# A change to a kernel

A Trainium2 kernel in raw Bass. Each change is traced through the code before it is run; then its result is given, and at the end why.

## The inputs

The reference program's inputs, by name, type and shape:

~~~text
x: float32 [4, 32, 128, 128]
L0_conv_filters: float32 [24, 2, 15, 15]
L0_conv_w1: float32 [32, 768]
L0_conv_b1: float32 [32]
L1_conv_weight: float32 [32, 32, 5, 5]
L2_conv_w1: float32 [32, 128]
L2_conv_b1: float32 [128]
L2_conv_w2: float32 [128, 288]
L2_conv_b2: float32 [288]
L3_conv_weights1: float32 [32, 32, 16, 16]
~~~

## The kernel

This version passes the check below. Parts that the changes do not touch are left out, as marked.

~~~python
import math
from contextlib import ExitStack
import numpy as np
import concourse.bass as bass
from concourse import mybir
from concourse.alu_op_type import AluOpType as ALU
F32 = mybir.dt.float32
F16 = mybir.dt.float16
ACT = mybir.ActivationFunctionType
AX = mybir.AxisListType
ABSMAX = bass.bass_isa.ReduceOp.absmax
B, C, H, W = 4, 32, 128, 128
P = 128
HR, WR = H // 2, W // 2
NPIX = HR * WR
SO = 24
KF = 15
M0 = 4 * SO
TINY = 1e-30
EPS = 1e-5
PADW = WR + 8
ROW = 2 * PADW
# ... lines 23 to 28 left out
NG = B * NQ
SLOTS = 4
# ... lines 31 to 45 stand in the diff
    with es:
        def sb(name, shape, dt=F32, stack=es):
            return stack.enter_context(nc.sbuf_tensor(name, shape, dt))
        def sem(name):
            return es.enter_context(nc.semaphore(name))
        X = sb("X", [P, B * NPIX])
        cst = sb("cst", [P, CONST_COLS])
        yscale = sb("yscale", [P, 1])
        lwh = sb("lwh", [P, K1, P], F16)
        lwl = sb("lwl", [P, K1, P], F16)
        lscale = sb("lscale", [P, 1])
        bst = sb("bst", [P, B * NCH, 6])
        mv = sb("mv", [P, B, 2])
        mom = sb("mom", [P, B, 2])
        red = sb("red", [P, B, 2])
        var = sb("var", [P, B])
        std = sb("std", [P, B])
        rstd = sb("rstd", [P, B])
        shift = sb("shift", [P, B])
# ... lines 65 to 70 left out
        wmax = sb("wmax", [P, 2])
        wall = sb("wall", [P, 2])
        wrec = sb("wrec", [P, 2])
        wload = sb("wload", [P, NPAIR * 3 * P])
# ... lines 75 to 79 left out
        fws = sb("fws", [P, 4, M0], F32, s0)
        fwh = sb("fwh", [P, 4, M0], F16, s0)
        fwl = sb("fwl", [P, 4, M0], F16, s0)
        w1h = sb("w1h", [P, NPAIR, 3, P], F16, s0)
        w1l = sb("w1l", [P, NPAIR, 3, P], F16, s0)
        w1x = sb("w1x", [P, 2, 2, P], F16, s0)
        HL = sb("HL", [P, HR, 2, PADW], F16, s0)
# ... lines 87 to 93 left out
        t32 = sb("t32", [P, NPIX], F32, s1)
        PH = sb("PH", [P, 2, 2, PR1, PC1], F16, s1)
# ... lines 96 to 105 stand in the diff
        krec = sb("krec", [P, 1], F32, s2)
        kscale = sb("kscale", [P, B], F32, s2)
        W2 = sb("W2", [P, K2 * 4, C], F32, s2)
        W2h = sb("W2h", [P, 2, K2, P], F16, s2)
        W2l = sb("W2l", [P, 2, K2, P], F16, s2)
# ... lines 111 to 116 left out
        G = sb("G", [P, 2, B * C], F32, s3)
        XX = sb("XX", [P, 2, B, 2, C], F32, s3)
        WW = sb("WW", [P, 2, C, 2, C], F32, s3)
        R = sb("R", [P, 2, B, C], F32, s3)
        LL = sb("LL", [P, 4, B, 4, C], F32, s3)
# ... lines 122 to 126 left out
        pc = es.enter_context(nc.psum_tensor("pc", [P, 4, CHUNK], F32))
        py = es.enter_context(nc.psum_tensor("py", [P, 2, CHUNK], F32))
        pn = es.enter_context(nc.psum_tensor("pn", [P, CHUNK], F32))
# ... lines 130 to 135 stand in the diff
        const_in = sem("const_in")
        xt_in = [sem(f"xt_in{b}") for b in range(B)]
        fw_in = sem("fw_in")
        w1_in = sem("w1_in")
# ... lines 140 to 145 left out
        frow_ready = sem("frow_ready")
        fcol_ready = sem("fcol_ready")
# ... lines 148 to 153 stand in the diff
        patch_in = [sem(f"patch_in{i}") for i in range(SLOTS)]
        conv_done = sem("conv_done")
# ... lines 156 to 172 left out
        x1_done = sem("x1_done")
        norm_ready = sem("norm_ready")
# ... lines 175 to 182 stand in the diff
        hid_ready = sem("hid_ready")
        k_sum = sem("k_sum")
        kmax_ready = sem("kmax_ready")
        kall_ready = sem("kall_ready")
# ... lines 187 to 201 left out
        inv_out = sem("inv_out")
# ... lines 203 to 219 stand in the diff
                    plane = 2 * pr + pcol
# ... lines 221 to 223 left out
                    sp.dma_start(planes_ap[:, plane, 0:top], flat[:, 0:top]).then_inc(zeros_out, 16)
                    sp.dma_start(planes_ap[:, plane, end:PLANE], flat[:, 0:PLANE - end]).then_inc(zeros_out, 16)
            sp.wait_ge(zeros_out, 16 * 8)
            sp.wait_ge(w1_split, 1)
            sp.dma_start(wload[:, 0:K1 * P], lw).then_inc(lw_in, 16)
            for b in range(B):
                sp.wait_ge(planes_out, (b + 1) * 64)
                with sp.Fori(0, NQ) as q:
                    with sp.Fori(0, CQ) as cq:
                        for s in range(SLOTS):
                            sp.wait_ge(conv_done, q * STEPS + cq * BODY
                                       + (b * NQ * STEPS + 3 * (s // 2 - 1) + AHEAD))
                            for plane in range(4):
# ... lines 237 to 240 left out
                                sp.dma_start(dst, src).then_inc(patch_in[s], 16)
            sp.wait_ge(y_out, 1 + NG)
            for b in range(B):
                if b >= 2:
                    sp.wait_ge(x1_done, b - 1)
                sp.dma_start(xin[:, b % 2, :], xn[:, b * NPIX:(b + 1) * NPIX]).then_inc(xn_in[b % 2], 16)
# ... lines 247 to 253 stand in the diff
            for s in range(4):
                sp.dma_start(bas[:, s, :], basis[s]).then_inc(bas_in[s], 16)
            for s in range(2):
                sp.dma_start(ibas[:, s, :, :], ibasis[s]).then_inc(ibas_in[s], 16)
            with sp.Fori(1, TT // 4) as t4:
                for s in range(4):
                    sp.wait_ge(spec_tile, 4 * t4 + (s - 3))
# ... lines 261 to 271 left out
        def _(gp):
            steps = [0]
            def link(ins):
                steps[0] += 1
                ins.then_inc(p_chain, 1)
                gp.wait_ge(p_chain, steps[0])
            nc.gpsimd.memset(HL[:, :, :, :], 0.0).then_inc(zeros_set, 1)
            nc.gpsimd.memset(zero16[:, :], 0.0)
# ... lines 280 to 287 stand in the diff
                hi = HL[:, :, 0, 4:4 + WR]
                lo = HL[:, :, 1, 4:4 + WR]
                if b == 0:
# ... lines 291 to 296 stand in the diff
                    link(nc.gpsimd.tensor_tensor(lo, xb3, hi, ALU.subtract))
                for a in range(2):
                    for e in range(2):
                        plane = 2 * (1 - a) + (1 - e)
                        at = (3 + a) * ROW - (1 - e)
                        g = 2 * a + e
# ... lines 303 to 315 stand in the diff
                n = WL[:, kt, 1, :].rearrange("p (o i) -> p o i", i=C)
                link(nc.gpsimd.tensor_tensor(WW[:, kt, :, 0, :], a, n, ALU.add))
                link(nc.gpsimd.tensor_tensor(WW[:, kt, :, 1, :], a, n, ALU.subtract))
            nc.gpsimd.tensor_scalar(WW[:, :, :, :, :].rearrange("p k o t i -> p (k o t i)"),
                                    WW[:, :, :, :, :].rearrange("p k o t i -> p (k o t i)"),
                                    0.5, None, ALU.mult).then_inc(ww_ready, 1)
            gp.wait_ge(ww_ready, 1)
            gp.wait_ge(XX_ready, 2)
            for b in range(B):
                nc.gpsimd.tensor_tensor(
                    prod[:, b, :, :], WW[:, 1, :, :, :].rearrange("p o t i -> p o (t i)"),
                    XX[:, 1, b, :, :].rearrange("p t i -> p (t i)").unsqueeze(1).broadcast_to([P, C, 2 * C]),
                    ALU.mult).then_inc(prod_ready, 1)
        @block.scalar
        def _(act):
# ... lines 331 to 337 stand in the diff
                                     ACT.Square).then_inc(square_done, 1)
                act.wait_ge(power_done, t + 1)
                nc.scalar.activation(mag[:, k % 2, :], power[:, k % 2, :], ACT.Sqrt).then_inc(mag_done, 1)
            def group_out(g):
                act.wait_ge(y_ready, g + 1)
                nc.scalar.activation(X[:, bass.ds(g * (2 * CHUNK), 2 * CHUNK)],
                                     py[:, :, :].rearrange("p h n -> p (h n)"), ACT.Identity,
                                     bias=cc("b1"), scale=yscale[:, 0:1]).then_inc(y_out, 1)
# ... lines 346 to 380 stand in the diff
                    act.wait_ge(xT_done, 2 * t2 + (s + 1 + 2))
                    nc.scalar.activation(xT[:, s, :], py[:, s, :], ACT.Identity).then_inc(xT_out, 1)
        @block.vector
        def _(ve):
            steps = [0]
            def link(ins):
                steps[0] += 1
                ins.then_inc(v_chain, 1)
                ve.wait_ge(v_chain, steps[0])
            def batch_stats(b):
                for i in range(NCH):
                    last = nc.vector.bn_stats(bst[:, i, :], X[:, b * NPIX + i * CHUNK:b * NPIX + (i + 1) * CHUNK])
                link(last)
            def aggregate(to, n):
                for i in range(n):
                    last = nc.vector.bn_aggr(to[:, i, :], bst[:, i * NCH:(i + 1) * NCH, :].rearrange("p n s -> p (n s)"))
                link(last)
            def moments_of(mv, n):
# ... lines 399 to 414 stand in the diff
                    ins.then_inc(done, 1)
# ... lines 416 to 429 stand in the diff
            for i in range(4):
                last = nc.vector.tensor_copy(frow[0:1, i * SO:(i + 1) * SO], fall[0:1, :])
            link(last)
            for j in range(2):
# ... lines 434 to 436 left out
                last = nc.vector.tensor_copy(frows[0:1, 2, 64 + j * 32:96 + j * 32], frow[0:1, 0:32])
            last.then_inc(frow_ready, 1)
            link(nc.vector.tensor_tensor(
                fws[:, :, :].rearrange("p g (x s) -> p (g x) s", s=SO),
                fws[:, :, :].rearrange("p g (x s) -> p (g x) s", s=SO),
# ... lines 442 to 448 stand in the diff
            ve.wait_ge(zeros_out, 16 * 8)
            link(nc.vector.tensor_copy(HL[:, :, 0, 4:4 + WR], xb3))
            nc.vector.tensor_tensor(HL[:, :, 1, 4:4 + WR], xb3, HL[:, :, 0, 4:4 + WR], ALU.subtract).then_inc(staged, 1)
            ve.wait_ge(fcol_ready, 1)
            link(nc.vector.tensor_copy(fcol[:, :], pw[:, 0:3]))
            ve.wait_ge(w1_in, 16)
            w1s = wload[:, :].rearrange("p (n t m) -> p n t m", n=NPAIR, t=3)
            for i in range(3):
                last = nc.vector.tensor_scalar(w1s[:, :, i, :], w1s[:, :, i, :], fcol[:, i:i + 1], None, ALU.mult)
            link(last)
            nc.vector.tensor_reduce(wmax[:, 0:1], wload[:, :], AX.X, ALU.max,
# ... lines 460 to 474 stand in the diff
                    pair = k // 3
                    ve.wait_ge(w1x_free, g * NPAIR + cq * 2 + (pair + 1))
                    for i, wt in enumerate((w1h, w1l)):
                        nc.vector.tensor_copy(w1x[:, pair, i, :],
                                              wt[:, bass.ds(cq * 2 + pair, 1), 2, :].rearrange("p o m -> p (o m)")
                                              ).then_inc(w1x_ready, 1)
                ve.wait_ge(square_done, t + 1)
                nc.vector.tensor_tensor(power[:, k % 2, :], sq[:, k % 2, 0, :], sq[:, k % 2, 1, :],
                                        ALU.add).then_inc(power_done, 1)
                ve.wait_ge(mag_done, t + 1)
                nc.vector.tensor_copy(mhl[:, k % 3, 0, :], mag[:, k % 2, :]).then_inc(mag_hi, 1)
                ve.wait_ge(mag_hi, t + 1)
                nc.vector.tensor_tensor(mhl[:, k % 3, 1, :], mag[:, k % 2, :], mhl[:, k % 3, 0, :],
                                        ALU.subtract).then_inc(maghl_done, 1)
            def group_stats(g):
                ve.wait_ge(y_out, g + 2)
                for i in range(2):
# ... lines 492 to 521 stand in the diff
                xb = X[:, b * NPIX:(b + 1) * NPIX]
                nc.vector.tensor_tensor(xb, xb, xin[:, b % 2, :], ALU.add).then_inc(x1_done, 1)
# ... lines 524 to 561 stand in the diff
                link(nc.vector.tensor_copy(rows[:, :, HR + 2, 1:1 + WR], rows[:, :, 2, 1:1 + WR]))
                nc.vector.tensor_copy(rows[:, :, :, 0], rows[:, :, :, 1])
# ... lines 564 to 566 left out
                nc.vector.tensor_copy(rows[:, :, :, WR + 2], rows[:, :, :, 2]).then_inc(padded, 1)
            def filters(k):
                b = JOBS[k][1]
                if b == 0:
                    ve.wait_ge(v_in, 32)
# ... lines 572 to 587 stand in the diff
                    W2[:, :, :], kk[:, :].unsqueeze(2).broadcast_to([P, 4 * K2, C]),
                    cc("chan").unsqueeze(1).broadcast_to([P, 4 * K2, C]), ALU.mult))
# ... lines 590 to 592 left out
                nc.vector.tensor_tensor(W2l[:, b % 2, :, :].rearrange("p s m -> p (s m)"), flat, fh,
                                        ALU.subtract).then_inc(filters_ready, 1)
# ... lines 595 to 615 stand in the diff
            finish_norm(LASTJOB, B)
            with ve.Fori(0, TT // 2) as t2:
                for s in range(2):
                    ve.wait_ge(xT_done, 2 * t2 + (s + 1))
                    for b in range(B):
                        last = nc.vector.tensor_scalar(xg[:, s, b, :], X[:, bass.ds(t2 * (2 * P) + (b * NPIX + s * P), P)],
# ... lines 622 to 665 left out
            for n in range(NCH):
                for b in range(B):
                    i = n * B + b
                    ve.wait_ge(inv_done, i + 1)
                    xc = X[:, b * NPIX + n * CHUNK:b * NPIX + (n + 1) * CHUNK]
                    nc.vector.tensor_tensor(xc, xc, pc[:, i % 4, :], ALU.add).then_inc(inv_out, 1)
# ... lines 672 to 697 stand in the diff
                slot = [(2 * pair + j) % SLOTS for j in range(2)]
# ... lines 699 to 730 left out
            def zeros(to, start, stop):
                return nc.tensor.matmul(to, zero16[:, :], zero16[:, :].unsqueeze(1).broadcast_to([P, 4, P]),
                                        start=start, stop=stop)
            def step(g, cq, s, ahead=True):
                if ahead:
                    pe.wait_ge(square_done, g * STEPS + cq * BODY + (s + 1))
                    conv(s + 2, g * CQ + cq + (s + 2) // BODY)
                mix(g, cq, s)
# ... lines 739 to 742 left out
            def close_sum():
                for h in range(2):
                    last = zeros(py[:, h, :], False, True)
# ... lines 746 to 751 stand in the diff
                    for s in range(BODY):
                        step(g, cq, s)
# ... lines 754 to 756 left out
            with pe.Fori(0, CQ - 1) as cq:
                for s in range(BODY):
                    step(g, cq, s)
# ... lines 760 to 790 stand in the diff
                    pe.wait_ge(v_in, 32)
# ... lines 792 to 810 stand in the diff
                pe.wait_ge(xg_ready, t + 1)
                for b in range(B):
                    last = nc.tensor.transpose(py[:, s % 2, b * P:(b + 1) * P], xg[:, s % 2, b, :], cc("ident"))
                last.then_inc(xT_done, 1)
# ... lines 815 to 842 left out
            for n in range(NCH):
                pe.wait_ge(ibas_in[n % 2], 16 * (n // 2 + 1))
                for b in range(B):
# ... lines 846 to 848 left out
                    for m in range(4):
                        last = nc.tensor.matmul(pc[:, i % 4, :], LL[:, m, b, :, :].rearrange("p g o -> p (g o)"),
# ... lines 851 to 858 stand in the diff
        at += n
    return where, at
CONST_AT, CONST_COLS = _const_columns()
def _shape_constants():
    p = np.arange(P)
    chan, ph = p % C, p // C
    parts = {}
# ... lines 866 to 870 left out
    m = np.arange(MODES * MODES)
    minus = (-(m // MODES)) % MODES * MODES + (-(m % MODES)) % MODES
# ... lines 873 to 884 stand in the diff
    parts["taps"] = taps.reshape(P, -1)
    k1, k2 = (m // MODES).reshape(2, P), (m % MODES).reshape(2, P)
    for name, f in (("cosw", np.cos), ("sinw", np.sin)):
        table = [[f(2 * math.pi * (k1[kt] * (g // 2) + k2[kt] * (g % 2)) / H) / H for g in range(4)] for kt in range(2)]
        parts[name] = np.array(table).transpose(2, 0, 1).reshape(P, 8)
# ... lines 890 to 914 left out
def _mix(w):
    one = np.zeros((C, 4, SO, 4, C), w.dtype)
    for g in range(4):
        one[:, g, :, g, :] = w.reshape(C, C, SO).transpose(1, 2, 0)
    rows = one.reshape(NPAIR, 2, M0, P).transpose(1, 2, 0, 3)
# ... lines 920 to 922 left out
    out[:64, :, 2] = rows[:, 64:].reshape(64, NPAIR, P)
# ... lines 924 to 938 stand in the diff
def _modes(w):
    n = np.roll(np.flip(w, (-2, -1)), (1, 1), (-2, -1))
    return [np.ascontiguousarray(v.transpose(2, 3, 1, 0)).reshape(2, P, C * C) for v in (w, n)]
def kernel(x, L0_conv_filters, L0_conv_w1, L0_conv_b1, L1_conv_weight, L2_conv_w1, L2_conv_b1, L2_conv_w2,
# ... lines 943 to 945 left out
    x = np.asarray(x)
# ... lines 947 to 953 stand in the diff
    basis, ibasis = _bases()
    w3, w3n = _modes(np.asarray(L3_conv_weights1))
    arrays = {
        "xt": _phases(x.transpose(0, 1, 3, 2)),
        "xn": _phases(x),
        "fw": _filters(np.asarray(L0_conv_filters)),
# ... lines 960 to 967 stand in the diff
        "basis": basis,
# ... lines 969 to 978 left out
~~~

## The check

Each version is built for the chip and then run in the instruction-level simulator with its race detector on. The run must end, and the outputs must be finite and agree with the reference within bounds. A version can fail by a data race, a semaphore race, a deadlock, NaN or inf, wrong values, a read of memory that it has not written, or a refusal by the build. The simulator fills memory that was never written with NaN and refuses most reads of bytes that still belong to an earlier tile.

## Change 1, to the kernel above

~~~diff
--- before.py
+++ after.py
@@ -31,15 +31,18 @@
 CQ = C // SLOTS
 CHUNK = 512
 NCH = NPIX // CHUNK
-K1 = 16
-K2 = 9
+K1 = 9
+K2 = 6
+TAPS = 9
+TILES = {1: [(i, 7) for i in range(0, 63, 7)] + [(63, 2)],
+         2: [(i, 8) for i in range(0, 64, 8)] + [(64, 1)]}
 PR1, PC1 = HR + 3, WR + 4
 MODES = 16
 NPAIR = C // 2
 STEPS = 3 * NPAIR
 BODY = 3 * SLOTS // 2
 AHEAD = BODY
-BANKS = 4
+FREE = 10
 TT = NPIX // P
 def build(nc, xt, xn, fw, w1, lw, v1, v2, w3, w3n, const, basis, ibasis, out):
     es = ExitStack()
@@ -96,10 +99,10 @@
         s1.close()
         s2 = ExitStack()
         v1s = sb("v1s", [C, P], F32, s2)
-        v2s = sb("v2s", [P, K2, P], F32, s2)
+        v2s = sb("v2s", [P, TAPS, P], F32, s2)
         hid = sb("hid", [P, 1], F32, s2)
         pool = sb("pool", [P, 2], F32, s2)
-        k9 = sb("k9", [P, K2], F32, s2)
+        k9 = sb("k9", [P, TAPS], F32, s2)
         kk = sb("kk", [P, K2 * 4], F32, s2)
         kmax = sb("kmax", [P, 1], F32, s2)
         kall = sb("kall", [P, 1], F32, s2)
@@ -130,6 +133,8 @@
         pw = es.enter_context(nc.psum_tensor("pw", [P, CHUNK], F32))
         planes = nc.dram_tensor("planes", [P, 4, PLANE], F16)
         planes_ap = planes.ap()
+        def bank(i):
+            return pc[:, i % 4, :] if i < 8 else py[:, i - 8, :]
         def cc(name):
             at, n = CONST_AT[name]
             return cst[:, at:at + n]
@@ -148,6 +153,8 @@
         fw_split = sem("fw_split")
         wmax_ready = sem("wmax_ready")
         wall_ready = sem("wall_ready")
+        wrec_ready = sem("wrec_ready")
+        w1_hi = sem("w1_hi")
         w1_split = sem("w1_split")
         lw_split = sem("lw_split")
         staged = sem("staged")
@@ -175,8 +182,10 @@
         border_clear = sem("border_clear")
         hi_done = sem("hi_done")
         padded = sem("padded")
-        chunk_done = sem("chunk_done")
-        chunk_out = sem("chunk_out")
+        tile_done = sem("tile_done")
+        tile_out = sem("tile_out")
+        lo_done = sem("lo_done")
+        lw_scale = sem("lw_scale")
         v_in = sem("v_in")
         pool_ready = sem("pool_ready")
         hid_sum = sem("hid_sum")
@@ -203,17 +212,19 @@
         saved = sem("saved")
         v_chain = sem("v_chain")
         p_chain = sem("p_chain")
-        LASTJOB = 2 + 2 * B
+        JOB1 = 3
+        LASTJOB = JOB1 + 2 * B
         JOBS = [(1, b) for b in range(B)] + [(2, b) for b in range(B)]
+        TILES_BEFORE = [sum(len(TILES[layer]) for layer, _ in JOBS[:k]) for k in range(2 * B + 1)]
         block = es.enter_context(nc.Block())
         @block.sync
         def _(sp):
+            sp.dma_start(fws[:, :, :].rearrange("p g m -> p (g m)"), fw).then_inc(fw_in, 16)
+            sp.dma_start(X[:, 0:NPIX], xt[:, 0:NPIX]).then_inc(xt_in[0], 16)
             sp.dma_start(cst[:, :], const).then_inc(const_in, 16)
-            sp.dma_start(fws[:, :, :].rearrange("p g m -> p (g m)"), fw).then_inc(fw_in, 16)
-            for b in range(B):
+            sp.dma_start(wload[:, :], w1).then_inc(w1_in, 16)
+            for b in range(1, B):
                 sp.dma_start(X[:, b * NPIX:(b + 1) * NPIX], xt[:, b * NPIX:(b + 1) * NPIX]).then_inc(xt_in[b], 16)
-                if b == 0:
-                    sp.dma_start(wload[:, :], w1).then_inc(w1_in, 16)
             sp.wait_ge(zeros_set, 1)
             for pr in range(2):
                 for pcol in range(2):
@@ -247,7 +258,7 @@
             sp.wait_ge(x1_done, B)
             sp.dma_start(v1s[:, :], v1).then_inc(v_in, 16)
             sp.dma_start(v2s[:, :, :].rearrange("p t m -> p (t m)"), v2).then_inc(v_in, 16)
-            sp.wait_ge(chunk_out, BANKS + 2 * B * NCH)
+            sp.wait_ge(tile_out, FREE + TILES_BEFORE[2 * B])
             for kt in range(2):
                 sp.dma_start(WL[:, kt, 0, :], w3[kt]).then_inc(w3_in, 16)
                 sp.dma_start(WL[:, kt, 1, :], w3n[kt]).then_inc(w3_in, 16)
@@ -280,8 +291,9 @@
             nc.gpsimd.memset(zero32[:, :], 0.0).then_inc(zeros_set, 1)
             gp.wait_ge(fmax_ready, 1)
             nc.gpsimd.partition_all_reduce(fall[:, :], fmax[:, :], P, ABSMAX).then_inc(fall_ready, 1)
-            gp.wait_ge(wmax_ready, 1)
-            nc.gpsimd.partition_all_reduce(wall[:, 0:1], wmax[:, 0:1], P, ABSMAX).then_inc(wall_ready, 1)
+            for i in range(2):
+                gp.wait_ge(wmax_ready, i + 1)
+                nc.gpsimd.partition_all_reduce(wall[:, i:i + 1], wmax[:, i:i + 1], P, ABSMAX).then_inc(wall_ready, 1)
             for b in range(B):
                 xb = X[:, b * NPIX:(b + 1) * NPIX]
                 xb3 = xb.rearrange("p (r w) -> p r w", w=WR)
@@ -291,6 +303,7 @@
                     gp.wait_ge(staged, 1)
                     gp.wait_ge(zeros_out, 16 * 8)
                 else:
+                    gp.wait_ge(norm_ready, 1)
                     link(nc.gpsimd.tensor_scalar(xb, xb, rstd[:, b:b + 1], shift[:, b:b + 1], ALU.mult, ALU.add))
                     gp.wait_ge(planes_out, 64 * b)
                     link(nc.gpsimd.tensor_copy(hi, xb3))
@@ -303,13 +316,29 @@
                         gp.dma_start(planes_ap[b * C:(b + 1) * C, plane, at:at + IMG_RUN],
                                      HL[32 * g:32 * g + 32, :, :, :].rearrange("p r h w -> p (r h w)")
                                      ).then_inc(planes_out, 16)
-            gp.wait_ge(wmax_ready, 2)
-            nc.gpsimd.partition_all_reduce(wall[:, 1:2], wmax[:, 1:2], P, ABSMAX).then_inc(wall_ready, 1)
+            gp.wait_ge(lw_scale, 1)
+            wl = wload[:, 0:K1 * P]
+            flat_h = lwh[:, :, :].rearrange("p s m -> p (s m)")
+            link(nc.gpsimd.tensor_scalar(wl, wl, wrec[:, 1:2], None, ALU.mult))
+            link(nc.gpsimd.tensor_copy(flat_h, wl))
+            nc.gpsimd.tensor_tensor(lwl[:, :, :].rearrange("p s m -> p (s m)"), wl, flat_h,
+                                    ALU.subtract).then_inc(lw_split, 1)
             gp.wait_ge(y_out, 1 + NG)
             nc.gpsimd.memset(PH[:, :, :, :, :].rearrange("p k h r w -> p (k h r w)"), 0.0).then_inc(border_clear, 1)
-            for b in range(B):
-                gp.wait_ge(kmax_ready, b + 1)
-                nc.gpsimd.partition_all_reduce(kall[:, :], kmax[:, :], P, ABSMAX).then_inc(kall_ready, 1)
+            def low_part(k):
+                layer, b = JOBS[k]
+                s = k % 2
+                gp.wait_ge(hi_done, 2 * (k + 1))
+                gp.wait_ge(border_clear, 1)
+                ins = nc.gpsimd.tensor_tensor(PH[:, s, 1, 1:1 + HR, 1:1 + WR],
+                                              t32[:, :].rearrange("p (r w) -> p r w", w=WR),
+                                              PH[:, s, 0, 1:1 + HR, 1:1 + WR], ALU.subtract)
+                ins.then_inc(lo_done, 1)
+            for k in range(2 * B):
+                if k >= B:
+                    gp.wait_ge(kmax_ready, k - B + 1)
+                    nc.gpsimd.partition_all_reduce(kall[:, :], kmax[:, :], P, ABSMAX).then_inc(kall_ready, 1)
+                low_part(k)
             gp.wait_ge(w3_in, 64)
             for kt in range(2):
                 a = WL[:, kt, 0, :].rearrange("p (o i) -> p o i", i=C)
@@ -331,7 +360,11 @@
             def root(j, n):
                 act.wait_ge(var_ready, j + 1)
                 nc.scalar.activation(std[:, 0:n], var[:, 0:n], ACT.Sqrt).then_inc(std_ready, 1)
-            root(0, B)
+            root(0, 1)
+            act.wait_ge(wrec_ready, 1)
+            nc.scalar.activation(w1h[:, :, :, :].rearrange("p n t m -> p (n t m)"), wload[:, :], ACT.Identity,
+                                 scale=wrec[:, 0:1]).then_inc(w1_hi, 1)
+            root(1, B - 1)
             def step(t, k, n=None):
                 act.wait_ge(conv_done, t + (1 + AHEAD))
                 nc.scalar.activation(sq[:, k % 2, :, :], pc[:, 2 * (k % 2):2 * (k % 2) + 2, :],
@@ -346,35 +379,38 @@
             act.wait_ge(const_in, 16)
             act.wait_ge(w1_split, 1)
             step(0, 0)
-            step(1, 1)
             with act.Fori(0, NG - 1) as g:
                 with act.Fori(0, CQ) as cq:
                     for s in range(BODY):
-                        step(g * STEPS + cq * BODY + (s + 2), s + 2)
+                        step(g * STEPS + cq * BODY + (s + 1), s + 1)
                 group_out(g)
             g = NG - 1
             with act.Fori(0, CQ - 1) as cq:
                 for s in range(BODY):
-                    step(cq * BODY + (g * STEPS + s + 2), s + 2)
-            for s in range(BODY - 2):
-                step(g * STEPS + (CQ - 1) * BODY + s + 2, s + 2)
+                    step(cq * BODY + (g * STEPS + s + 1), s + 1)
+            for s in range(BODY - 1):
+                step(g * STEPS + (CQ - 1) * BODY + s + 1, s + 1)
             group_out(g)
-            root(1, B)
-            act.wait_ge(norm_ready, 1)
+            root(2, B)
+            act.wait_ge(norm_ready, 2)
             for b in range(B):
                 xb = X[:, b * NPIX:(b + 1) * NPIX]
                 nc.scalar.activation(xb, xb, ACT.Identity, bias=shift[:, b:b + 1],
                                      scale=rstd[:, b:b + 1]).then_inc(in_done, 1)
             for k, (layer, b) in enumerate(JOBS):
-                root(2 + k, 1)
-                act.wait_ge(norm_ready, 2 + k)
+                root(JOB1 + k, 1)
+                act.wait_ge(norm_ready, 3 + k)
                 if k < 2:
                     act.wait_ge(border_clear, 1)
                 else:
-                    act.wait_ge(chunk_done, NCH * (k - 1))
-                nc.scalar.activation(PH[:, k % 2, 0, 1:1 + HR, 1:1 + WR],
-                                     X[:, b * NPIX:(b + 1) * NPIX].rearrange("p (r w) -> p r w", w=WR),
+                    act.wait_ge(tile_done, TILES_BEFORE[k - 1])
+                if k >= 1:
+                    act.wait_ge(lo_done, k)
+                xb = X[:, b * NPIX:(b + 1) * NPIX]
+                nc.scalar.activation(PH[:, k % 2, 0, 1:1 + HR, 1:1 + WR], xb.rearrange("p (r w) -> p r w", w=WR),
                                      ACT.Identity, bias=shift[:, 0:1], scale=rstd[:, 0:1]).then_inc(hi_done, 1)
+                nc.scalar.activation(t32[:, :], xb, ACT.Identity, bias=shift[:, 0:1],
+                                     scale=rstd[:, 0:1]).then_inc(hi_done, 1)
             root(LASTJOB, B)
             with act.Fori(0, TT // 2) as t2:
                 for s in range(2):
@@ -399,16 +435,16 @@
                 nc.vector.tensor_copy(mom[:, 0:n, 0], mv[:, 0:n, 0])
                 link(nc.vector.tensor_tensor(mom[:, 0:n, 1], mv[:, 0:n, 0], mv[:, 0:n, 0], ALU.mult))
                 nc.vector.tensor_tensor(mom[:, 0:n, 1], mom[:, 0:n, 1], mv[:, 0:n, 1], ALU.add).then_inc(moments, 1)
-            def finish_norm(j, n, done=None):
+            def finish_norm(j, n, done=None, first=0):
+                r, sh = rstd[:, first:first + n], shift[:, first:first + n]
                 ve.wait_ge(group_sums, j + 1)
                 link(nc.vector.tensor_copy(red[:, 0:n, :].rearrange("p n s -> p (n s)"), pn[:, 0:2 * n]))
                 link(nc.vector.tensor_tensor(var[:, 0:n], red[:, 0:n, 0], red[:, 0:n, 0], ALU.mult))
                 link(nc.vector.tensor_tensor(var[:, 0:n], red[:, 0:n, 1], var[:, 0:n], ALU.subtract))
                 nc.vector.tensor_scalar(var[:, 0:n], var[:, 0:n], 0.0, EPS, ALU.max, ALU.add).then_inc(var_ready, 1)
                 ve.wait_ge(std_ready, j + 1)
-                link(nc.vector.reciprocal(rstd[:, 0:n], std[:, 0:n]))
-                ins = nc.vector.scalar_tensor_tensor(shift[:, 0:n], red[:, 0:n, 0], -1.0, rstd[:, 0:n],
-                                                     ALU.mult, ALU.mult)
+                link(nc.vector.reciprocal(r, std[:, 0:n]))
+                ins = nc.vector.scalar_tensor_tensor(sh, red[:, 0:n, 0], -1.0, r, ALU.mult, ALU.mult)
                 if done is None:
                     link(ins)
                 else:
@@ -416,14 +452,10 @@
             ve.wait_ge(fw_in, 16)
             nc.vector.tensor_reduce(fmax[:, :], fws[:, :, :].rearrange("p g (x s) -> p s (g x)", s=SO),
                                     AX.X, ALU.max, apply_absolute_value=True).then_inc(fmax_ready, 1)
-            for b in range(B):
-                ve.wait_ge(xt_in[b], 16)
-                for i in range(NCH):
-                    last = nc.vector.bn_stats(bst[:, b * NCH + i, :],
-                                              X[:, b * NPIX + i * CHUNK:b * NPIX + (i + 1) * CHUNK])
-            link(last)
-            aggregate(mv, B)
-            moments_of(mv, B)
+            ve.wait_ge(xt_in[0], 16)
+            batch_stats(0)
+            aggregate(mv, 1)
+            moments_of(mv, 1)
             ve.wait_ge(fall_ready, 1)
             link(nc.vector.tensor_scalar(fall[:, :], fall[:, :], TINY, None, ALU.max))
             link(nc.vector.reciprocal(frec[:, :], fall[:, :]))
@@ -442,7 +474,7 @@
                 frec[:, :].unsqueeze(1).broadcast_to([P, 16, SO]), ALU.mult))
             link(nc.vector.tensor_copy(fwh[:, :, :], fws[:, :, :]))
             nc.vector.tensor_tensor(fwl[:, :, :], fws[:, :, :], fwh[:, :, :], ALU.subtract).then_inc(fw_split, 1)
-            finish_norm(0, B)
+            finish_norm(0, 1)
             xb = X[:, 0:NPIX]
             xb3 = xb.rearrange("p (r w) -> p r w", w=WR)
             link(nc.vector.tensor_scalar(xb, xb, rstd[:, 0:1], shift[:, 0:1], ALU.mult, ALU.add))
@@ -460,15 +492,27 @@
                                     apply_absolute_value=True).then_inc(wmax_ready, 1)
             ve.wait_ge(wall_ready, 1)
             link(nc.vector.tensor_scalar(yscale[:, :], wall[:, 0:1], TINY, None, ALU.max))
-            link(nc.vector.reciprocal(wrec[:, 0:1], yscale[:, :]))
-            link(nc.vector.tensor_scalar(wload[:, :], wload[:, :], wrec[:, 0:1], None, ALU.mult))
-            flat_h = w1h[:, :, :, :].rearrange("p n t m -> p (n t m)")
-            link(nc.vector.tensor_copy(flat_h, wload[:, :]))
-            nc.vector.tensor_tensor(w1l[:, :, :, :].rearrange("p n t m -> p (n t m)"), wload[:, :], flat_h,
-                                    ALU.subtract).then_inc(w1_split, 1)
+            nc.vector.reciprocal(wrec[:, 0:1], yscale[:, :]).then_inc(wrec_ready, 1)
+            for b in range(1, B):
+                ve.wait_ge(xt_in[b], 16)
+                for i in range(NCH):
+                    last = nc.vector.bn_stats(bst[:, (b - 1) * NCH + i, :],
+                                              X[:, b * NPIX + i * CHUNK:b * NPIX + (i + 1) * CHUNK])
+                if b == 1:
+                    ve.wait_ge(w1_hi, 1)
+                    nc.vector.scalar_tensor_tensor(w1l[:, :, :, :].rearrange("p n t m -> p (n t m)"), wload[:, :],
+                                                   wrec[:, 0:1], w1h[:, :, :, :].rearrange("p n t m -> p (n t m)"),
+                                                   ALU.mult, ALU.subtract).then_inc(w1_split, 1)
+            link(last)
+            aggregate(mv, B - 1)
+            moments_of(mv, B - 1)
+            finish_norm(1, B - 1, norm_ready, first=1)
             ve.wait_ge(lw_in, 16)
-            wl = wload[:, 0:K1 * P]
-            nc.vector.tensor_reduce(wmax[:, 1:2], wl, AX.X, ALU.max, apply_absolute_value=True).then_inc(wmax_ready, 1)
+            nc.vector.tensor_reduce(wmax[:, 1:2], wload[:, 0:K1 * P], AX.X, ALU.max,
+                                    apply_absolute_value=True).then_inc(wmax_ready, 1)
+            ve.wait_ge(wall_ready, 2)
+            link(nc.vector.tensor_scalar(lscale[:, :], wall[:, 1:2], TINY, None, ALU.max))
+            nc.vector.reciprocal(wrec[:, 1:2], lscale[:, :]).then_inc(lw_scale, 1)
             def step(g, cq, k):
                 t = g * STEPS + cq * BODY + k
                 if k % 3 == 2:
@@ -492,30 +536,22 @@
                     nc.vector.bn_stats(bst[:, bass.ds(g * 2 + i, 1), :].rearrange("p o s -> p (o s)"),
                                        X[:, bass.ds(g * (2 * CHUNK) + i * CHUNK, CHUNK)]).then_inc(group_stat, 1)
             step(0, 0, 0)
-            step(0, 0, 1)
             with ve.Fori(0, NG - 1) as g:
                 with ve.Fori(0, CQ) as cq:
                     for s in range(BODY):
-                        step(g, cq, s + 2)
+                        step(g, cq, s + 1)
                 group_stats(g)
             g = NG - 1
             with ve.Fori(0, CQ - 1) as cq:
                 for s in range(BODY):
-                    step(g, cq, s + 2)
-            for s in range(BODY - 2):
-                step(g, CQ - 1, s + 2)
+                    step(g, cq, s + 1)
+            for s in range(BODY - 1):
+                step(g, CQ - 1, s + 1)
             group_stats(g)
             ve.wait_ge(group_stat, 2 * NG)
-            ve.wait_ge(wall_ready, 2)
-            link(nc.vector.tensor_scalar(lscale[:, :], wall[:, 1:2], TINY, None, ALU.max))
-            link(nc.vector.reciprocal(wrec[:, 1:2], lscale[:, :]))
-            link(nc.vector.tensor_scalar(wl, wl, wrec[:, 1:2], None, ALU.mult))
-            link(nc.vector.tensor_copy(lwh[:, :, :].rearrange("p s m -> p (s m)"), wl))
-            nc.vector.tensor_tensor(lwl[:, :, :].rearrange("p s m -> p (s m)"), wl,
-                                    lwh[:, :, :].rearrange("p s m -> p (s m)"), ALU.subtract).then_inc(lw_split, 1)
             aggregate(mv, B)
             moments_of(mv, B)
-            finish_norm(1, B, norm_ready)
+            finish_norm(2, B, norm_ready)
             for b in range(B):
                 ve.wait_ge(xn_in[b % 2], 16 * (b // 2 + 1))
                 ve.wait_ge(in_done, b + 1)
@@ -524,38 +560,33 @@
             ve.wait_ge(x1_done, B)
             def prepare(k):
                 layer, b = JOBS[k]
-                s = k % 2
                 if layer == 2:
-                    ve.wait_ge(chunk_out, BANKS + NCH * (b + 1))
+                    ve.wait_ge(tile_out, FREE + TILES_BEFORE[b + 1])
                 batch_stats(b)
                 aggregate(mv, 1)
                 moments_of(mv, 1)
-                finish_norm(2 + k, 1, norm_ready)
-                ve.wait_ge(norm_ready, 2 + k)
+                if k >= 1:
+                    ve.wait_ge(hi_done, 2 * k)
+                finish_norm(JOB1 + k, 1, norm_ready)
                 if layer == 2:
+                    ve.wait_ge(norm_ready, 3 + k)
                     nc.vector.tensor_scalar(pool[:, 0:1], pn[:, 2:3], rstd[:, 0:1], shift[:, 0:1],
                                             ALU.mult, ALU.add).then_inc(pool_ready, 1)
                     filters(k)
-                if k < 2:
-                    ve.wait_ge(border_clear, 1)
-                else:
-                    ve.wait_ge(chunk_done, NCH * (k - 1))
-                    if k in (B, B + 1):
-                        for r0, r1 in ((0, 1), (1 + HR, PR1)):
-                            link(nc.vector.memset(PH[:, s, :, r0:r1, :], 0.0))
-                        for c0, c1 in ((0, 1), (1 + WR, PC1)):
-                            link(nc.vector.memset(PH[:, s, :, :, c0:c1], 0.0))
-                xb = X[:, b * NPIX:(b + 1) * NPIX]
-                link(nc.vector.tensor_scalar(t32[:, :], xb, rstd[:, 0:1], shift[:, 0:1], ALU.mult, ALU.add))
-                ve.wait_ge(hi_done, k + 1)
-                hi = PH[:, s, 0, 1:1 + HR, 1:1 + WR]
-                lo = PH[:, s, 1, 1:1 + HR, 1:1 + WR]
-                ins = nc.vector.tensor_tensor(lo, t32[:, :].rearrange("p (r w) -> p r w", w=WR), hi, ALU.subtract)
+            def border(k):
+                layer, b = JOBS[k]
+                s = k % 2
+                rows = PH[:, s, :, :, :]
+                ve.wait_ge(lo_done, k + 1)
                 if layer == 2:
-                    ins.then_inc(padded, 1)
+                    if k >= B + 2:
+                        nc.vector.memset(rows[:, :, 0, 0:1], 0.0).then_inc(padded, 1)
+                        return
+                    for r0, r1 in ((0, 1), (1 + HR, PR1)):
+                        link(nc.vector.memset(rows[:, :, r0:r1, :], 0.0))
+                    link(nc.vector.memset(rows[:, :, :, 0:1], 0.0))
+                    nc.vector.memset(rows[:, :, :, 1 + WR:PC1], 0.0).then_inc(padded, 1)
                     return
-                link(ins)
-                rows = PH[:, s, :, :, :]
                 nc.vector.tensor_copy(rows[:, :, 0, 1:1 + WR], rows[:, :, 1, 1:1 + WR])
                 nc.vector.tensor_copy(rows[0:64, :, HR + 1, 1:1 + WR], rows[0:64, :, HR, 1:1 + WR])
                 nc.vector.tensor_copy(rows[64:128, :, HR + 1, 1:1 + WR], rows[64:128, :, HR - 1, 1:1 + WR])
@@ -572,16 +603,16 @@
                 ve.wait_ge(hid_sum, b + 1)
                 nc.vector.tensor_scalar(hid[:, :], pw[:, 8:9], cc("vb1"), 0.0, ALU.add, ALU.max).then_inc(hid_ready, 1)
                 ve.wait_ge(k_sum, b + 1)
-                link(nc.vector.tensor_tensor(k9[:, :], pw[:, 16:16 + K2], cc("vb2"), ALU.add))
+                link(nc.vector.tensor_tensor(k9[:, :], pw[:, 16:16 + TAPS], cc("vb2"), ALU.add))
                 nc.vector.tensor_reduce(kmax[:, :], k9[:, :], AX.X, ALU.max,
                                         apply_absolute_value=True).then_inc(kmax_ready, 1)
                 ve.wait_ge(kall_ready, b + 1)
                 link(nc.vector.tensor_scalar(kscale[:, b:b + 1], kall[:, :], TINY, None, ALU.max))
                 link(nc.vector.reciprocal(krec[:, :], kscale[:, b:b + 1]))
                 link(nc.vector.tensor_scalar(k9[:, :], k9[:, :], krec[:, 0:1], None, ALU.mult))
-                masks = cc("taps").rearrange("p (t n) -> p t n", t=K2)
+                masks = cc("taps").rearrange("p (t n) -> p t n", t=TAPS)
                 link(nc.vector.tensor_scalar(kk[:, :], masks[:, 0, :], k9[:, 0:1], None, ALU.mult))
-                for t in range(1, K2):
+                for t in range(1, TAPS):
                     link(nc.vector.scalar_tensor_tensor(kk[:, :], masks[:, t, :], k9[:, t:t + 1], kk[:, :],
                                                         ALU.mult, ALU.add))
                 link(nc.vector.tensor_tensor(
@@ -595,21 +626,36 @@
             def evict(k):
                 layer, b = JOBS[k]
                 scale = lscale[:, 0:1] if layer == 1 else kscale[:, b:b + 1]
-                for n in range(NCH):
-                    ve.wait_ge(chunk_done, NCH * k + n + 1)
-                    xc = X[:, b * NPIX + n * CHUNK:b * NPIX + (n + 1) * CHUNK]
-                    nc.vector.scalar_tensor_tensor(xc, pc[:, n % 4, :], scale, xc, ALU.mult,
-                                                   ALU.add).then_inc(chunk_out, 1)
+                xb = X[:, b * NPIX:(b + 1) * NPIX].rearrange("p (r w) -> p r w", w=WR)
+                for i, (w0, n) in enumerate(TILES[layer]):
+                    ve.wait_ge(tile_done, TILES_BEFORE[k] + i + 1)
+                    parts = [(32 * g, 32, g // 2, g % 2) for g in range(4)] if layer == 1 else \
+                        [(64 * a, 64, a, 0) for a in range(2)]
+                    cols = WR + 1 if layer == 1 else WR
+                    acc = bank(i)[:, 0:n * cols].rearrange("p (r w) -> p r w", w=cols)
+                    todo = []
+                    for at, size, a, e in parts:
+                        lo, hi = max(w0 - a, 0), min(w0 + n - a, HR)
+                        if lo < hi:
+                            todo.append((slice(at, at + size), lo, hi, lo + a - w0, e))
+                    for ps, lo, hi, r, e in todo:
+                        last = nc.vector.scalar_tensor_tensor(xb[ps, lo:hi, :], acc[ps, r:r + hi - lo, e:e + WR],
+                                                              scale[ps], xb[ps, lo:hi, :], ALU.mult, ALU.add)
+                    last.then_inc(tile_out, 1)
             prepare(0)
+            border(0)
             prepare(1)
+            border(1)
             evict(0)
             for k in range(2, 2 * B + 1):
                 if k < 2 * B:
                     prepare(k)
                 evict(k - 1)
+                if k < 2 * B:
+                    border(k)
                 if k > B:
                     b = k - 1 - B
-                    ve.wait_ge(chunk_out, BANKS + NCH * k)
+                    ve.wait_ge(tile_out, FREE + TILES_BEFORE[k])
                     batch_stats(b)
                     link(nc.vector.bn_aggr(mv3[:, b, :], bst[:, 0:NCH, :].rearrange("p n s -> p (n s)")))
             moments_of(mv3, B)
@@ -672,26 +718,25 @@
         @block.tensor
         def _(pe):
             nc.tensor.sem_inc(conv_done, AHEAD)
-            nc.tensor.sem_inc(chunk_out, BANKS)
+            nc.tensor.sem_inc(tile_out, FREE)
             nc.tensor.sem_inc(w1x_free, 2)
             nc.tensor.sem_inc(y_out, 1)
             nc.tensor.sem_inc(xT_done, 2)
             def stats(j, n, pooled=False):
                 pe.wait_ge(moments, j + 1)
-                ins = nc.tensor.matmul(pn[:, 0:2 * n], cc("channel" if j == 1 else "group"),
+                ins = nc.tensor.matmul(pn[:, 0:2 * n], cc("channel" if j == 2 else "group"),
                                        mom[:, 0:n, :].rearrange("p n s -> p (n s)"), start=True, stop=True)
                 if pooled:
                     ins = nc.tensor.matmul(pn[:, 2:4], cc("channel"), mom[:, 0:1, :].rearrange("p n s -> p (n s)"),
                                            start=True, stop=True)
                 ins.then_inc(group_sums, 1)
             pe.wait_ge(const_in, 16)
-            stats(0, B)
+            stats(0, 1)
             pe.wait_ge(frow_ready, 1)
             for i in range(3):
                 last = nc.tensor.matmul(pw[:, i:i + 1], frows[0:1, i, :], cc("one")[0:1, :], start=True, stop=True)
             last.then_inc(fcol_ready, 1)
             pe.wait_ge(fw_split, 1)
-            pe.wait_ge(w1_split, 1)
             pe.wait_ge(zeros_set, 2)
             def conv(k, quad):
                 pair, kind = k // 3, k % 3
@@ -746,6 +791,8 @@
                 last.then_inc(y_ready, 1)
             conv(0, 0)
             conv(1, 0)
+            pe.wait_ge(w1_split, 1)
+            stats(1, B - 1)
             with pe.Fori(0, NG - 1) as g:
                 open_sum(g)
                 with pe.Fori(0, CQ) as cq:
@@ -760,31 +807,42 @@
             for s in range(BODY):
                 step(g, CQ - 1, s, ahead=s < BODY - 2)
             close_sum()
-            stats(1, B)
+            stats(2, B)
             pe.wait_ge(lw_split, 1)
+            def window_sum(k, to, row, rows, done=True):
+                layer, b = JOBS[k]
+                nx, cols = (3, WR + 1) if layer == 1 else (3, WR)
+                total, mm = 3 * (K1 if layer == 1 else K2), 0
+                for s in range(total // 3):
+                    sy, sx = s // nx, s % nx
+                    if layer == 1:
+                        hi, lo = lwh[:, s, :], lwl[:, s, :]
+                    else:
+                        hi, lo = W2h[:, b % 2, s, :], W2l[:, b % 2, s, :]
+                    for wt, h in ((hi, 0), (hi, 1), (lo, 0)):
+                        last = nc.tensor.matmul(to, wt, PH[:, k % 2, h, bass.ds(row + sy, rows), sx:sx + cols],
+                                                start=(mm == 0), stop=(mm == total - 1))
+                        mm += 1
+                last.then_inc(tile_done, 1)
             def block_conv(k, half):
                 layer, b = JOBS[k]
-                side = 4 if layer == 1 else 3
                 if half == 0:
                     pe.wait_ge(padded, k + 1)
                     if layer == 2:
                         pe.wait_ge(filters_ready, b + 1)
-                with pe.Fori(0, BANKS) as i:
-                    pe.wait_ge(chunk_out, i + (NCH * k + BANKS * half + 1))
-                    mm, total = 0, 3 * side * side
-                    for s in range(side * side):
-                        sy, sx = s // side - 1, s % side - 1
-                        if layer == 1:
-                            hi, lo = lwh[:, s, :], lwl[:, s, :]
-                        else:
-                            hi, lo = W2h[:, b % 2, s, :], W2l[:, b % 2, s, :]
-                        for wt, h in ((hi, 0), (hi, 1), (lo, 0)):
-                            last = nc.tensor.matmul(
-                                pc[:, bass.ds(i, 1), :].rearrange("p o n -> p (o n)"), wt,
-                                PH[:, k % 2, h, bass.ds(i * 8 + (half * 32 + 1 + sy), 8), 1 + sx:1 + sx + WR],
-                                start=(mm == 0), stop=(mm == total - 1))
-                            mm += 1
-                    last.then_inc(chunk_done, 1)
+                rows, cols = (7, WR + 1) if layer == 1 else (8, WR)
+                before = TILES_BEFORE[k]
+                freed = FREE + ((TILES_BEFORE[k - 1] + 4 if k else -6) if half == 0 else before) + 1
+                with pe.Fori(0, 4) as i:
+                    pe.wait_ge(tile_out, i + freed)
+                    window_sum(k, pc[:, bass.ds(i, 1), 0:rows * cols].rearrange("p o n -> p (o n)"),
+                               i * rows + half * 4 * rows, rows)
+                if half == 1:
+                    for i in range(8, len(TILES[layer])):
+                        row, n = TILES[layer][i]
+                        if k:
+                            pe.wait_ge(tile_out, FREE + before)
+                        window_sum(k, bank(i)[:, 0:n * cols], row, n)
             def filter_net(k):
                 b = JOBS[k][1]
                 if b == 0:
@@ -792,19 +850,19 @@
                 pe.wait_ge(pool_ready, b + 1)
                 nc.tensor.matmul(pw[:, 8:9], v1s[:, :], pool[0:C, 0:1], start=True, stop=True).then_inc(hid_sum, 1)
                 pe.wait_ge(hid_ready, b + 1)
-                for t in range(K2):
+                for t in range(TAPS):
                     last = nc.tensor.matmul(pw[:, 16 + t:17 + t], v2s[:, t, :], hid[:, :], start=True, stop=True)
                 last.then_inc(k_sum, 1)
-            stats(2, 1)
+            stats(JOB1, 1)
             for k in range(2 * B):
                 block_conv(k, 0)
                 if k + 1 < 2 * B:
-                    stats(3 + k, 1, pooled=k + 1 >= B)
+                    stats(JOB1 + 1 + k, 1, pooled=k + 1 >= B)
                     if k + 1 >= B:
                         filter_net(k + 1)
                 block_conv(k, 1)
             stats(LASTJOB, B)
-            pe.wait_ge(chunk_out, BANKS + 2 * B * NCH)
+            pe.wait_ge(tile_out, FREE + TILES_BEFORE[2 * B])
             for m in range(4):
                 zeros(pc[:, m, :], True, False)
             def transposes(t, s):
@@ -851,8 +909,8 @@
                                                 ibas[:, n % 2, m, :], start=(m == 0), stop=(m == 3))
                     last.then_inc(inv_done, 1)
 def _const_columns():
-    widths = [("group", P), ("channel", P), ("ident", P), ("mirror", 4 * P), ("taps", K2 * 4 * K2), ("chan", C),
-              ("cosw", 8), ("sinw", 8), ("one", 1), ("b1", 1), ("vb1", 1), ("vb2", K2)]
+    widths = [("group", P), ("channel", P), ("ident", P), ("mirror", 4 * P), ("taps", TAPS * 4 * K2), ("chan", C),
+              ("cosw", 8), ("sinw", 8), ("one", 1), ("b1", 1), ("vb1", 1), ("vb2", TAPS)]
     at, where = 0, {}
     for name, n in widths:
         where[name] = (at, n)
@@ -873,12 +931,12 @@
     full = np.zeros((2 * P, 2 * P))
     full[minus, m] = 1.0
     parts["mirror"] = full.reshape(2, P, 2, P).transpose(1, 0, 2, 3).reshape(P, 4 * P)
-    taps = np.zeros((P, K2, K2, 2, 2))
+    taps = np.zeros((P, TAPS, K2, 2, 2))
     for q in range(4):
         for s in range(K2):
             for a in range(2):
                 for e in range(2):
-                    dy = 2 * (s // 3 - 1) + q // 2 - a + 1
+                    dy = 2 * (s // 3) + q // 2 - (2 - a) + 1
                     dx = 2 * (s % 3 - 1) + q % 2 - e + 1
                     if 0 <= dy < 3 and 0 <= dx < 3:
                         taps[ph == q, 3 * dy + dx, s, a, e] = 1.0
@@ -924,15 +982,15 @@
     out[64:, :, 2] = rows[:, :32].reshape(64, NPAIR, P)
     return out.reshape(P, NPAIR * 3 * P)
 def _blocks(w):
-    out = np.zeros((2, 2, C, 4, 4, 2, 2, C), w.dtype)
+    out = np.zeros((2, 2, C, 3, 3, 2, 2, C), w.dtype)
     for a in range(2):
         for e in range(2):
-            for sy in range(4):
-                for sx in range(4):
+            for sy in range(3):
+                for sx in range(3):
                     for oa in range(2):
                         for oe in range(2):
-                            i = 3 - (2 * (sy - 1) + a - oa)
-                            j = 3 - (2 * (sx - 1) + e - oe)
+                            i = 3 - (2 * sy + a - (2 - oa))
+                            j = 3 - (2 * sx + e - (2 - oe))
                             if 0 <= i < 5 and 0 <= j < 5:
                                 out[a, e, :, sy, sx, oa, oe, :] = w[:, :, i, j].T
     return out.reshape(P, K1 * P)
@@ -947,7 +1005,7 @@
     parts = _shape_constants()
     parts["b1"] = np.tile(np.asarray(L0_conv_b1), 4)[:, None]
     parts["vb1"] = np.asarray(L2_conv_b1)[:, None]
-    parts["vb2"] = np.tile(np.asarray(L2_conv_b2).reshape(C, K2), (4, 1))
+    parts["vb2"] = np.tile(np.asarray(L2_conv_b2).reshape(C, TAPS), (4, 1))
     const = np.zeros((P, CONST_COLS), np.float32)
     for name, (at, n) in CONST_AT.items():
         const[:, at:at + n] = parts[name]
@@ -960,8 +1018,8 @@
         "w1": _mix(np.asarray(L0_conv_w1)),
         "lw": _blocks(np.asarray(L1_conv_weight)),
         "v1": np.ascontiguousarray(L2_conv_w1),
-        "v2": np.ascontiguousarray(np.tile(np.asarray(L2_conv_w2).reshape(P, C, K2).transpose(0, 2, 1),
-                                           (1, 1, 4))).reshape(P, K2 * P),
+        "v2": np.ascontiguousarray(np.tile(np.asarray(L2_conv_w2).reshape(P, C, TAPS).transpose(0, 2, 1),
+                                           (1, 1, 4))).reshape(P, TAPS * P),
         "w3": w3,
         "w3n": w3n,
         "const": const,
~~~

### Trace

1. Hunks in order.
   - Constants: K1 16→9, K2 9→6, TAPS, TILES (10 tiles in layer 1, 9 in layer 2), FREE=10.
   - v2s and k9 are sized by TAPS. `bank(i)` maps tiles 0-7 to pc and 8-9 to py.
   - New semaphores: wrec_ready, w1_hi, tile_done, tile_out, lo_done, lw_scale. JOB1=3, TILES_BEFORE.
   - SP: load order changed, and its wait before the w3 loads is on tile_out.
   - Pool: both wmax reductions now sit before the batch loop; `norm_ready` wait for b>=1; lw split moved here; low_part added.
   - ACT: root(0,1), w1h conversion, root(1,B-1), pipeline offset 2→1, t32 written by ACT.
   - Vector: batch 0 statistics first, then batches 1-3, w1l, finish_norm(1), lw maximum, lscale; new prepare, border and evict.
   - PE: stats(0,1), stats(1,B-1) after two convs, window_sum, new block_conv counts.
   - Host: taps and blocks retabulated.

2. Does the w1 split stay ordered? Vector ends with `nc.vector.reciprocal(wrec[:, 0:1], yscale[:, :]).then_inc(wrec_ready, 1)`. ACT waits wrec_ready 1, writes w1h from wload and increments w1_hi. Vector waits w1_hi 1, then forms w1l as wload*wrec − w1h. The wrec written by Vector is covered through ACT's wait. SP overwrites wload only after `sp.wait_ge(w1_split, 1)`, which follows both readers. The numbers agree, since wload is no longer scaled in place.

3. How does ACT reach w1h? `root(0, 1)` needs var_ready 1, from finish_norm(0,1), which needs group_sums 1 from `stats(0, 1)` on PE. PE needs only const_in and moments 1 for that. Moments 1 comes after batch 0 arrives. This start-up chain moves.

4. When does Pool start writing planes? Its order is now: memsets; fmax_ready 1 and the fall reduction; then
   `for i in range(2): gp.wait_ge(wmax_ready, i + 1)` with a reduction each; only then `for b in range(B)`. For b=0 the loop waits staged 1 and zeros_out 128 and issues the DMAs that increment planes_out. So planes_out cannot leave 0 until wmax_ready reaches 2. Before the change the wait for 2 stood after that loop.

5. Who brings wmax_ready to 2? The first increment is the reduction over the whole of wload, before `ve.wait_ge(wall_ready, 1)`. Pool serves i=0 and wall_ready becomes 1, so Vector goes on. The second is `nc.vector.tensor_reduce(wmax[:, 1:2], wload[:, 0:K1 * P], ...)`. In Vector's program it follows: wrec_ready, the loop b=1..3, w1l, aggregate, moments_of(mv, B-1) (moments 2), `finish_norm(1, B - 1, norm_ready, first=1)`, and lw_in 16. Since lw_in follows w1_split on SP, it is reachable. finish_norm(1) starts with `ve.wait_ge(group_sums, j + 1)`, that is 2.

6. Who brings group_sums to 2? `stats(1, B - 1)` on PE. Its place in PE's program:
   `conv(0, 0)`, `conv(1, 0)`, `pe.wait_ge(w1_split, 1)`, `stats(1, B - 1)`. PE's wait on w1_split is met by step 2, but the two convs come first. stats(1) is not issued until their waits are met.

7. What do the convs need? conv picks `slot = [(2 * pair + j) % SLOTS for j in range(2)]`; conv(0) uses slots 0 and 1. Its body (699 on) is left out. The slots are filled by SP's `sp.dma_start(dst, src).then_inc(patch_in[s], 16)`, one semaphore per slot, and here PE has to wait for patch_in before its first conv consumes the DMA-filled slots 0 and 1; those waits can stand only in the omitted lines. The Trainium skill's DMA page says that landed data is known only from the full completion count, so without such a wait the matmul would read a slot not yet loaded.

8. When does SP issue those patches? For b=0, after `sp.wait_ge(planes_out, (b + 1) * 64)`, i.e. 64: sixteen per DMA, four DMAs of Pool's b=0 trip. By step 4 that trip is behind wmax_ready 2.
   The ring, with values: Pool stands at wmax_ready 2 (value 1). Vector stands at group_sums 2 (value 1). PE stands in conv(0,0) at patch_in[0] (value 0). SP stands at planes_out 64 (value 0), which only Pool raises. Can another increment break it? In the printed lines planes_out is raised only in Pool's loop and wmax_ready only by the two Vector reductions. PE's initial sem_inc lines raise conv_done, tile_out, w1x_free, y_out and xT_done, none of these. ACT stands in root(1,B-1) at var_ready 2 and cannot help. The ring closes on every schedule.

9. Does anything fail earlier? Batch 1-3 statistics write bst from index 0; the earlier reader is aggregate(mv,1), linked. The pn read of finish_norm(0) is linked before moments 2, and PE rewrites pn only in stats(1). ACT's read of wload and Vector's bn_stats touch different tensors. Pool's second reduction, which would read wmax[:,1:2], is never issued. Nothing before the stop looks unordered.

10. Remaining places, briefly. Tile waits: k=0 half 0 waits 10−6+1=5..8 against an initial 10, so it passes; half 1 waits 11..14, the evictions of tiles 0..3 that held banks 0..3. For k=1 half 0, 10+0+4+1=15..18 equals evictions of job 0's tiles 4..7. Job 1's half 1 waits 21..24, its own tiles 0..3. Tiles 8 and 9 of k=1 wait 20, all of job 0.
    Extents: layer 1 tile 9 is row 63, two rows, sy up to 2, so rows to 66 of 67; columns 2+65=67 of 68; 7*65=455 fits one bank. Layer 2 uses 8*64=512, exactly one bank.

11. norm_ready counts: finish_norm(1) gives 1, (2) gives 2, job k gives 3+k; Pool waits 1, ACT 2 and 3+k. These match. t32 is reused after `act.wait_ge(lo_done, k)`, and rstd after `ve.wait_ge(hi_done, 2 * k)`. Both are guarded.

12. Weighing. The later tile and normalisation changes count out. The fault met first is the hoisted second maximum reduction on Pool: it waits for a maximum that Vector computes after a PE result that itself stands behind patches whose planes Pool has yet to write. It depends on one unprinted line, conv's wait on patch_in, whose need is fixed by the slot DMAs. The forecast is that the run stops early with Pool, Vector, PE and SP waiting on each other.

Verdict before the run: it deadlocks (chance of passing: 3 in 100).

### Result

The version deadlocked.

~~~text
DeadlockException: Deadlock detected!
simulate(): machine quiescent with 19 timeline(s) still parked — deadlock:
  core 0 I-1093: parked on SemWait { wait: SyncWait { sync_type: semaphore, id: 140, ant_name: Some("group_sums"), wait_mode: sem_ge_imm, wait_value: Some(2), wait_reg: None }, receive_overhead_ns: 7 }
  core 0 I-2472: parked on SemWait { wait: SyncWait { sync_type: semaphore, id: 123, ant_name: Some("patch_in0"), wait_mode: sem_ge_imm, wait_value: Some(64), wait_reg: None }, receive_overhead_ns: 12 }
  core 0 I-628: parked on SemWait { wait: SyncWait { sync_type: semaphore, id: 116, ant_name: Some("wmax_ready"), wait_mode: sem_ge_imm, wait_value: Some(2), wait_reg: None }, receive_overhead_ns: 35 }
[cut]
~~~

## Trying a fix

Steps 4 to 8 found this ring. The message parks Vector at group_sums 2, PE at patch_in0 64 and Pool at wmax_ready 2; its printed part omits SP at planes_out 64. Pool has to issue batch 0's four plane DMAs before waiting for the second maximum.

~~~diff
--- before.py
+++ after.py
@@ -292,7 +292,6 @@
             gp.wait_ge(fmax_ready, 1)
             nc.gpsimd.partition_all_reduce(fall[:, :], fmax[:, :], P, ABSMAX).then_inc(fall_ready, 1)
-            for i in range(2):
-                gp.wait_ge(wmax_ready, i + 1)
-                nc.gpsimd.partition_all_reduce(wall[:, i:i + 1], wmax[:, i:i + 1], P, ABSMAX).then_inc(wall_ready, 1)
+            gp.wait_ge(wmax_ready, 1)
+            nc.gpsimd.partition_all_reduce(wall[:, 0:1], wmax[:, 0:1], P, ABSMAX).then_inc(wall_ready, 1)
             for b in range(B):
                 xb = X[:, b * NPIX:(b + 1) * NPIX]
@@ -305,4 +304,7 @@
                 else:
                     gp.wait_ge(norm_ready, 1)
+                    if b == 1:
+                        gp.wait_ge(wmax_ready, 2)
+                        nc.gpsimd.partition_all_reduce(wall[:, 1:2], wmax[:, 1:2], P, ABSMAX).then_inc(wall_ready, 1)
                     link(nc.gpsimd.tensor_scalar(xb, xb, rstd[:, b:b + 1], shift[:, b:b + 1], ALU.mult, ALU.add))
                     gp.wait_ge(planes_out, 64 * b)
~~~

Batch 0's four DMAs now precede the second wait, so planes_out reaches 64, the patches load, PE reaches stats(1, B - 1), and Vector can raise norm_ready to 1 and wmax_ready to 2. Pool then raises wall_ready to 2 before normalising batch 1. The counts are unchanged and the reduction uses separate columns. The risk lies in the later tile rewrite, which has never run; its printed waits and extents count out. Chance of passing: 82 in 100.

The patched version passed the check.

The patched version passed, which confirms that the ring is gone and that no later fault hid behind it in the simulator; it was not run on a chip. The patch cures the fault. Both reductions stay ahead of Pool's own work on batches 1 to 3, so most of the hoist is kept. As in change 1, batch 1's normalisation on Pool still stands behind `lw_in` and the second maximum, although `norm_ready` 1 alone would order its data.

## Why change 1 failed

The rule, from the code: a queue stops at its first unmet wait, so no wait may stand ahead of work on which its own producer depends. Before the change Pool met the wait for 2 only after the whole batch loop, and the PE results that Vector needed ahead of the second maximum (`group_sums` 1 and `fcol_ready` 1) came before PE's first conv. A chip would hang likewise: the Trainium skill's page on debugging hangs lists an unsatisfiable set of waits as a cause (not run).

The trace in hindsight. Steps 4 to 8 decided the case and hold. Step 7 rested on the left-out body of conv for the `patch_in` wait; the parked I-2472 settles that doubt. The stops of SP and ACT are derived from the code. The tile counts of step 10 (5..8, 11..14, 15..18, 21..24, 20) recompute correctly; the failing run never reached them, and the patched version, which keeps those lines, gives no sign against them. No second fault was named, and none showed.

To carry over. When a wait is moved ahead of other work on its queue, or its producer gains a new dependency, follow that producer's chain through every queue and check that it does not need work that stands behind the wait.
